# A change to a kernel

A Trainium2 kernel in raw Bass. Each change is traced through the code before it is run; then its result is given, and at the end why.

## The inputs

From the reference program:

~~~python
kernel_name = 'mk_audio_tower_d2_tok_audfeat768_r4_dc8526'
~~~

The reference program's inputs, by name, type and shape:

~~~text
x: float32 [16, 750, 192]
L0_tok_gamma: float32 [192]
L0_tok_beta: float32 [192]
L0_tok_w: float32 [192]
L0_tok_b: float32 [1]
L0_attn_log_lambda: float32 [192, 16]
L0_attn_Wd: float32 [192, 192]
L0_attn_bd: float32 [192]
L0_attn_WB: float32 [16, 192]
L0_attn_WC: float32 [16, 192]
L0_attn_Wout: float32 [192, 3072]
L0_attn_bout: float32 [192]
L0_ffn_gate_w: float32 [192, 16]
L0_ffn_gate_b: float32 [16]
L0_ffn_bias: float32 [16]
L0_ffn_Wu: float32 [16, 192, 128]
L0_ffn_bu: float32 [16, 128]
L0_ffn_Wg: float32 [16, 192, 128]
L0_ffn_bg: float32 [16, 128]
L0_ffn_Wd: float32 [16, 128, 192]
L0_ffn_bd: float32 [16, 192]
L0_ffn_sWu: float32 [192, 128]
L0_ffn_sbu: float32 [128]
L0_ffn_sWg: float32 [192, 128]
L0_ffn_sbg: float32 [128]
L0_ffn_sWd: float32 [128, 192]
L0_ffn_sbd: float32 [192]
L1_attn_w_qkv: float32 [576, 192]
L1_attn_b_qkv: float32 [576]
L1_attn_w_proj: float32 [192, 192]
L1_attn_b_proj: float32 [192]
L1_ffn_ln_w: float32 [192]
L1_ffn_w_router: float32 [192, 16]
L1_ffn_wi: float32 [16, 192, 768]
L1_ffn_wo: float32 [16, 768, 192]
~~~

## The kernel

This version passes the check below. Parts that the changes do not touch are left out, as marked.

~~~python
from contextlib import ExitStack
import concourse.bass as bass
from concourse import mybir
F32 = mybir.dt.float32
BF16 = mybir.dt.bfloat16
F32R = mybir.dt.float32r
I32 = mybir.dt.int32
U32 = mybir.dt.uint32
ALU = mybir.AluOpType
ACT = mybir.ActivationFunctionType
AX = mybir.AxisListType.X
NB, N_IN, D = 16, 750, 192
S = 525
# ... lines 14 to 21 left out
    def sem(name):
        mine.append(nc.alloc_semaphore(prefix + name))
        return mine[-1]
# ... lines 25 to 29 left out
class Steps:
    def __init__(self, eng, sem, per=0, turn=0):
        self.eng, self.sem, self.base, self.n, self.per = eng, sem, turn * per, 0, per
    def after(self, ins):
        ins.then_inc(self.sem, 1)
        self.n += 1
        self.eng.wait_ge(self.sem, self.base + self.n)
# ... lines 37 to 39 left out
    def wait(self, back=0):
        if self.n > back:
            self.eng.wait_ge(self.sem, self.base + (self.n - back))
# ... lines 43 to 52 left out
def token_selection(nc, x, gamma, beta, w, b0, score_d, h0):
    P, G = 125, N_IN // 125
    NP, RP, RS = NB // 2, 4, 2
    PER_S, PER_R = 3 + RSQRT_STEPS + 4, 3
    with ExitStack() as ctx:
        sb = lambda name, shape, dt=F32: ctx.enter_context(nc.sbuf_tensor("a_" + name, shape, dt))
        sem = semaphores(nc, ctx, "a_")
# ... lines 60 to 82 left out
        s_v, s_r = sem("s_v"), sem("s_r")
# ... lines 84 to 86 left out
        def _(sp):
# ... lines 88 to 95 left out
            for dst, src in ((gam, gamma), (bet, beta), (wr, w)):
                sp.dma_start(dst[:, :], src.rearrange("(a d) -> a d", a=1).broadcast_to([P, D])).then_inc(s_const, 16)
            sp.dma_start(bb[:, :], b0.rearrange("(a d) -> a d", a=1).broadcast_to([P, 1])).then_inc(s_const, 16)
# ... lines 99 to 227 left out
def at(turn, per, n):
    return turn * per + (CREDIT + n)
# ... lines 230 to 235 left out
def two_a_turn(eng, n, body):
    with eng.Fori(0, n // 2 - 1) as i:
        for k in range(2):
            body(i * 2 + k, i, k, 0)
    for k in range(2):
        body(n - 2 + k, n // 2 - 1, k, 1 + k)
def written_out(n, body):
    for c in range(n):
        body(c, c // 2, c % 2, max(0, c - (n - 3)))
CREDIT = 64
def ssm(nc, h0, loglam, wd, bd, wb, wc, wout, bout, ct_d, h1):
# ... lines 247 to 250 left out
    RING = 4
# ... lines 252 to 260 left out
        sb = lambda name, shape, dt=F32: ctx.enter_context(nc.sbuf_tensor("b_" + name, shape, dt))
        ps = lambda name, shape: ctx.enter_context(nc.psum_tensor("b_" + name, shape, F32))
        sem = semaphores(nc, ctx, "b_")
# ... lines 264 to 595 left out
            def body(b, i, k, first, last):
                for u in range(NU):
                    if u < NU - 2:
                        spread(b, k, u + 2)
                    elif not last:
                        spread(b + 1, 1 - k, u + 2 - NU)
                    if u >= LAG or not first:
                        project(b, u - LAG)
                    if u in FRONT_AT and not last:
                        front_pe(b + 1, i + k, 1 - k, FRONT_AT[u])
# ... lines 606 to 671 left out
def dense_experts(nc, h1, gate_w, gate_b, bias, wu, bu, wg, bg, wd, bd, swu, sbu, swg, sbg, swd, sbd, wt_d, h2):
    E, HID, G = 16, 128, 8
# ... lines 674 to 694 left out
        sem = semaphores(nc, ctx, "cw_")
# ... lines 696 to 726 left out
        sb = lambda name, shape, dt=F32: ctx.enter_context(nc.sbuf_tensor("c_" + name, shape, dt))
        ps = lambda name, shape: ctx.enter_context(nc.psum_tensor("c_" + name, shape, F32))
        sem = semaphores(nc, ctx, "c_")
# ... lines 730 to 754 left out
        s_w, s_id0, s_id, s_bn, s_bc, s_va, s_ro, s_go = (sem(n) for n in (
            "s_w", "s_id0", "s_id", "s_bn", "s_bc", "s_va", "s_ro", "s_go"))
# ... lines 757 to 794 left out
            def body(c, i, k, last):
                rows(c + 3)
                sp.wait_ge(s_out[k], i * 16)
                sp.dma_start(y[:, k, :, :], tiles(h1, c)).then_inc(s_y[k], 16)
                if last < 2:
                    weights(c + 1, range(len(GROUPS)))
                store(c, k)
# ... lines 802 to 831 left out
            def body(c, i, k, last):
                for e in range(EA):
                    r = (e + k) % 2
                    pool.wait_ge(s["hi"], at(c, EA, e + 1))
                    pool.wait_ge(s["dn"], at(c, EA, e - 1))
                    nc.gpsimd.tensor_tensor(ap[LO][:, r, :], ac[:, r, :], ap[HI][:, r, :].bitcast(F32), ALU.subtract)\
                        .then_inc(s["lo"], 1)
                    if e in XL_AT and last < 2:
                        x_low(c + 1, 1 - k, XL_AT[e])
# ... lines 841 to 1109 left out
def row_statistics(nc, st, go, rows, n, stats, mv, ve, rs, hh, nb_, eps, done):
# ... lines 1111 to 1114 left out
    st.eng.sem_inc(go, 1)
# ... lines 1116 to 1121 left out
MAGIC = 1.5 * 2.0 ** 23
NHD, HD, HG = 12, 16, 3
# ... lines 1124 to 1127 left out
def attention_inputs(nc, ctx0, h2, w_qkv, b_qkv, w_proj, xn_d, xt_d, v_d, qk_d, vq_d, K):
    v, a = nc.vector, nc.scalar
    with ExitStack() as ctx:
        sb = lambda name, shape, dt=F32: ctx.enter_context(nc.sbuf_tensor("d_" + name, shape, dt))
        sem = semaphores(nc, ctx, "d_")
# ... lines 1133 to 1143 left out
        s_w, s_v, s_v2, s_go, s_id0, s_id, s_all, s_t, s_tc, s_m0, s_gs = (sem(n) for n in (
# ... lines 1145 to 1152 left out
        def _(sp):
# ... lines 1154 to 1167 left out
            def turn(b, i, k, last):
# ... lines 1169 to 1175 left out
        def _(pool):
# ... lines 1177 to 1180 left out
            pool.memset(K["amax"][:, :], 0.0).then_inc(s_id0, 1)
# ... lines 1182 to 1188 left out
            pool.wait_ge(s_m0, 1)
            pool.partition_all_reduce(K["gmax"][:, 0:3], K["amax"][:, 0:3], 128, bass.bass_isa.ReduceOp.max)\
                .then_inc(s_all, 1)
# ... lines 1192 to 1194 left out
            def body(b, i, k, last):
                act.wait_ge(s["stat"], at(b, 1, 1))
                act.wait_ge(s["max"], at(b, 1, -1))
                act.wait_ge(s_out[k], i * 16)
                act.sem_inc(s_go, 1)
                for t in range(TT):
                    ins = act.activation(xn[:, k, t, :], h[:, k, t, :], ACT.Identity, bias=nb_[:, k, t:t + 1],
                                         scale=rs[:, k, t:t + 1])
                ins.then_inc(s["xn"], 1)
            two_a_turn(act, NB, body)
        @block.vector
        def _(dve):
# ... lines 1207 to 1217 left out
            def body(b, i, k, last):
                if last < 2:
                    stat(b + 1, i + k, 1 - k)
                dve.wait_ge(s["xn"], at(b, 1, 1))
                st = Steps(dve, s_mx, 1, b)
                st.after(v.tensor_reduce(m1[:, :], xn[:, k, :, :].rearrange("p t d -> p (t d)"), AX, ALU.max,
                                         apply_absolute_value=True))
                v.tensor_tensor(K["amax"][0:TP, 0:1], K["amax"][0:TP, 0:1], m1[:, :], ALU.max).then_inc(s["max"], 1)
                dve.wait_ge(s["max"], at(b, 1, 1))
                st.end()
# ... lines 1228 to 1230 left out
            st.counted(v.tensor_reduce(K["amax"][0:KC, 1:2], wq_n[:, :, :].rearrange("p r c -> p (r c)"), AX, ALU.max,
                                      apply_absolute_value=True))
            v.tensor_reduce(K["amax"][0:KC, 2:3], wp_n[:, :, :].rearrange("p r c -> p (r c)"), AX, ALU.max,
                            apply_absolute_value=True).then_inc(s_m0, 1)
            dve.wait_ge(s_all, 1)
# ... lines 1236 to 1238 left out
            st.after(v.tensor_scalar(wp_n[:, :, :], wp_n[:, :, :], K["inv"][0:KC, 2:3], MAGIC, ALU.mult, ALU.add))
            for r in range(2):
                st.after(v.tensor_scalar(wp_b[:, r, :, 0:HD], wp_n[:, r, :].rearrange("p (h d) -> p h d", d=HD),
                                         -MAGIC, None, ALU.add))
# ... lines 1243 to 1271 left out
    for again in range(2):
        with ExitStack() as ctx:
# ... lines 1274 to 1289 left out
            s_v, s_go, s_all, s_m0, s_k, s_gs = (sem(n) for n in ("s_v", "s_go", "s_all", "s_m0", "s_k", "s_gs"))
# ... lines 1291 to 1295 left out
            if again == 0:
                R = 8
                @block.sync
                def _(sp):
                    def body(b, i, k, last):
                        sp.wait_ge(s["xr"], at(b, 1, -1))
                        sp.sem_inc(s_gs, 1)
                        sp.dma_start(x[:, k, :], xn_d[b]).then_inc(s_x[k], 16)
# ... lines 1304 to 1312 left out
                    def turn(b, i, k, last):
# ... lines 1314 to 1316 left out
                    two_a_turn(sp, NB, turn)
# ... lines 1318 to 1321 left out
                def _(pool):
                    pool.wait_ge(s_m0, 1)
                    pool.partition_all_reduce(K["gmax"][:, 3:6], K["amax"][:, 3:6], 128, bass.bass_isa.ReduceOp.max)\
                        .then_inc(s_all, 1)
                @block.tensor
                def _(pe):
# ... lines 1328 to 1357 left out
                    two_a_turn(pe, NB, body)
                @block.scalar
                def _(act):
# ... lines 1361 to 1376 left out
                    two_a_turn(act, NB, body)
                @block.vector
                def _(dve):
# ... lines 1380 to 1382 left out
                    st0 = Steps(dve, s_k)
                    def integers(b, i, k):
                        dve.wait_ge(s_x[k], i * 16 + 16)
                        dve.wait_ge(s["xb"], at(b, 1, -1))
                        v.tensor_scalar(xr[:, k, :], x[:, k, :], K["inv"][0:TP, 0:1], MAGIC, ALU.mult, ALU.add)\
# ... lines 1388 to 1390 left out
                        v.tensor_scalar(xb[:, k, :], xr[:, k, :], -MAGIC, None, ALU.add).then_inc(s["xb"], 1)
                    integers(0, 0, 0)
                    def body(b, i, k, last):
                        PER = 5
                        st = Steps(dve, s_v, PER, b)
                        for r in range(6):
                            dve.wait_ge(s["y"], at(b, 6, r + 1))
                            v.tensor_reduce(mtq[:, r:r + 1], y[:, r % 2, :], AX, ALU.max,
                                            apply_absolute_value=True).then_inc(s["max"], 1)
# ... lines 1400 to 1415 left out
                        st.after(v.tensor_reduce(mt[0:TP, 2:3], vb[:, k, :, :].rearrange("p t d -> p (t d)"), AX,
                                                 ALU.max, apply_absolute_value=True))
                        dve.wait_ge(s["max"], at(b, 6, 6))
                        st.after(v.tensor_reduce(mt[:, 0:2], mtq[:, :].rearrange("p (a g) -> p a g", a=2), AX,
                                                 ALU.max))
                        st.after(v.tensor_tensor(K["amax"][:, 3:5], K["amax"][:, 3:5], mt[:, 0:2], ALU.max))
                        st.after(v.tensor_tensor(K["amax"][0:TP, 5:6], K["amax"][0:TP, 5:6], mt[0:TP, 2:3], ALU.max))
                        st.n += 1
                        dve.sem_inc(s_v, 1)
                        st.end()
                    two_a_turn(dve, NB, body)
                    dve.sem_inc(s_m0, 1)
                    dve.wait_ge(s_all, 1)
# ... lines 1429 to 1434 left out
                    st0.after(v.tensor_reduce(K["padc"][:, :], K["pad"][:, :, :].rearrange("p j i -> p (j i)"), AX,
# ... lines 1436 to 1440 left out
            else:
                @block.sync
                def _(sp):
# ... lines 1444 to 1450 left out
                    def turn(b, i, k, last):
# ... lines 1452 to 1462 left out
                    two_a_turn(sp, NB, turn)
# ... lines 1464 to 1467 left out
                def _(pool):
                    pool.memset(vq[:, :, :, :, :], 0.0).then_inc(s_m0, 1)
                @block.tensor
                def _(pe):
                    pe.sem_inc(s["qk"], CREDIT)
                    def body(b, i, k, last):
                        pe.wait_ge(s_x[k], i * 32 + 32)
                        for r in range(6):
                            pe.wait_ge(s["y"], at(b, 6, r - 2))
                            for lo, hi in CUT:
                                for c in range(KT):
                                    ins = pe.matmul(pQ[:, r % 3, OFF + lo:OFF + hi], K["wT"][:, c, r * 128:(r + 1) * 128],
                                                    xT[:, k, c, lo:hi], start=(c == 0), stop=(c == KT - 1))
                            ins.then_inc(s["qk"], 1)
                    two_a_turn(pe, NB, body)
                @block.scalar
                def _(act):
                    act.sem_inc(s["y"], CREDIT)
                    def body(b, i, k, last):
                        act.wait_ge(s["max"], at(b, 1, -1))
                        for r in range(6):
                            act.wait_ge(s["qk"], at(b, 6, r + 1))
                            act.activation(y[:, k, r, :], pQ[:, r % 3, OFF:OFF + S], ACT.Identity,
                                           bias=K["bqi"][:, r:r + 1], scale=K["cqi"][:, r // 3:r // 3 + 1])\
                                .then_inc(s["y"], 1)
                    two_a_turn(act, NB, body)
                @block.vector
                def _(dve):
                    for n in ("max", "vb", "xb", "q"):
                        dve.sem_inc(s[n], CREDIT)
                    dve.wait_ge(s_m0, 1)
                    def body(b, i, k, last):
                        dve.wait_ge(s_x[k], i * 32 + 32)
                        dve.wait_ge(s["xb"], at(b, 1, -1))
                        v.tensor_scalar(xr[:, k, :], vb[:, k, :, :].rearrange("p t d -> p (t d)"),
                                        K["inv"][0:TP, 5:6], MAGIC, ALU.mult, ALU.add).then_inc(s["vb"], 1)
# ... lines 1504 to 1506 left out
                        v.tensor_scalar(vq[:, k, :, :, 0:HD].rearrange("p t h d -> p (t h) d"),
                                        xr[:, k, :].rearrange("p (t d) -> p t d", d=HD), -MAGIC, None,
# ... lines 1509 to 1511 left out
                        v.tensor_scalar(qk[:, k, :, :], y[:, k, :, :], MAGIC, -MAGIC, ALU.add, ALU.add)\
# ... lines 1513 to 1515 left out
                    two_a_turn(dve, NB, body)
def attention(nc, h2, w_qkv, b_qkv, w_proj, b_proj, scratch, h3, until=9):
    with ExitStack() as ctx0:
        sb = lambda name, shape, dt=F32: ctx0.enter_context(nc.sbuf_tensor("k_" + name, shape, dt))
        K = {
# ... lines 1521 to 1523 left out
            "bv": sb("bv", [TP, D]), "amax": sb("amax", [128, 8]), "gmax": sb("gmax", [128, 8]),
            "sc": sb("sc", [128, 8]), "inv": sb("inv", [128, 8]), "cq": sb("cq", [128, 1]),
            "cqi": sb("cqi", [128, 2]), "co": sb("co", [128, 3]), "cs": sb("cs", [128, 1]), "csi": sb("csi", [128, 1]),
            "s_b": ctx0.enter_context(nc.semaphore("k_s_b")),
# ... lines 1528 to 1532 left out
QM, QR = 512, S - 512
NT = 17
ST = 20
def heads_apart(pool, sem, mask, n=1):
# ... lines 1537 to 1550 left out
def attention_heads(nc, scratch, K, b_proj, h2, h3):
# ... lines 1552 to 1554 left out
    with ExitStack() as ctx:
        sb = lambda name, shape, dt=F32: ctx.enter_context(nc.sbuf_tensor("g_" + name, shape, dt))
        sem = semaphores(nc, ctx, "g_")
        RING, NQ = 4, HG * NT
# ... lines 1559 to 1564 left out
        pS = ctx.enter_context(nc.psum_tensor("g_pS", [128, RING, 1024], F32))
        s_m0, s_all, s_v, s_go, s_i, s_k, s_qt = (sem(n) for n in (
            "s_m0", "s_all", "s_v", "s_go", "s_i", "s_k", "s_qt"))
        s_q = [sem(f"s_q{k}") for k in range(2)]
        s_o = [sem(f"s_o{k}") for k in range(2)]
# ... lines 1570 to 1575 left out
        def _(sp):
# ... lines 1577 to 1580 left out
            def turn(b, i, k, last):
# ... lines 1582 to 1585 left out
                sp.dma_start(scratch["st"][b].rearrange("p (a q) -> p a q", a=2), stt[:, k, :, 0:NS_]).then_inc(s_o[k], 16)
                sp.wait_ge(s_o[k], i * 144 + 16)
                rest = scratch["st"][b, 0:QR, :].rearrange("p (a g c) -> p a g c", a=2, g=HG)
                for j in range(4):
                    for a in range(2):
                        sp.dma_start(rest[:, a, :, 16 + j], stt[HP * j:HP * j + QR, k, a, NS_:NS_ + HG],
                                     allow_slow_non_contiguous=True).then_inc(s_o[k], 16)
            for k in range(2):
                load(k, 0, k)
            written_out(NB, turn)
            for k in range(2):
                sp.wait_ge(s_o[k], 144 * (NB // 2))
        @block.gpsimd
        def _(pool):
            pool.memset(low[:, :], 3.0e38).then_inc(s_i, 1)
            pool.memset(stt[:, :, 0, :], 0.0).then_inc(s_i, 1)
            pool.memset(stt[:, :, 1, :], 1.0e6).then_inc(s_i, 1)
            pool.memset(qt[:, :, :, :, :], 0.0).then_inc(s_i, 1)
            heads_apart(pool, s_k, mask)
            pool.wait_ge(s_k, 3)
            pool.wait_ge(s_i, 4)
            def body(b, i, k, last):
                pool.wait_ge(s_q[k], i * 16 + 16)
                pool.wait_ge(s["S"], at(b, NQ, -NQ))
                blocks(pool, qt[:, k, :, :, 0:QR], qk[:, k, 0:HG, QM:S], mask).then_inc(s_qt, 1)
                for q in range(NQ):
                    c = column(q)
                    pool.wait_ge(s["max"], at(b, NQ, q + 1))
                    if q == 0:
                        pool.wait_ge(s_o[k], i * 144)
                    pool.tensor_tensor(stt[:, k, 0, c:c + 1], raw[:, k, c:c + 1], K["cs"][:, 0:1],
                                       ALU.mult).then_inc(s["mn"], 1)
            pool.sem_inc(s["mn"], CREDIT)
            written_out(NB, body)
            pool.wait_ge(s_m0, 1)
            pool.partition_all_reduce(K["gmax"][:, 6:7], K["amax"][:, 6:7], 128, MAXR).then_inc(s_all, 1)
        @block.tensor
        def _(pe):
            pe.sem_inc(s["S"], CREDIT)
            def body(b, i, k, last):
                pe.wait_ge(s_q[k], i * 16 + 16)
                for q in range(NQ):
# ... lines 1628 to 1637 left out
                    for lo, hi in CUT:
                        ins = pe.matmul(pS[:, slot, OFF + lo:OFF + hi], mine, qk[at_, k, 3 + g, lo:hi],
                                        start=True, stop=True)
                    ins.then_inc(s["S"], 1)
            written_out(NB, body)
        @block.scalar
        def _(act):
            act.sem_inc(s["exp"], CREDIT)
            act.wait_ge(s_i, 4)
# ... lines 1647 to 1649 left out
            def body(b, i, k, last):
                act.wait_ge(s_o[k], i * 144)
                act.wait_ge(s["min"], at(b, 1, 0))
                for q in range(NQ):
                    c = column(q)
                    act.wait_ge(s["mn"], at(b, NQ, q + 1))
                    x = pS[:, q % RING, OFF:OFF + S]
                    nc.scalar.activation(x, x, ACT.Exp, bias=stt[:, k, 0, c:c + 1], scale=cs,
                                         accum_out=stt[:, k, 1, c:c + 1]).then_inc(s["exp"], 1)
            written_out(NB, body)
        @block.vector
        def _(dve):
            for n in ("max", "min"):
                dve.sem_inc(s[n], CREDIT)
            dve.wait_ge(s_i, 4)
            def lowest(b, k):
                st = Steps(dve, s_v, 1, b + 1)
                dve.wait_ge(s["exp"], at(b, NQ, NQ))
                st.after(v.tensor_reduce(m1[:, :], stt[:, k, 1, :], AX, ALU.min))
                v.tensor_tensor(low[:, :], low[:, :], m1[:, :], ALU.min).then_inc(s["min"], 1)
                dve.wait_ge(s["min"], at(b, 1, 2))
            def body(b, i, k, last):
                dve.wait_ge(s["mn"], at(b, NQ, -NQ))
                for q in range(NQ):
                    c = column(q)
                    dve.wait_ge(s["S"], at(b, NQ, q + 1))
                    v.tensor_reduce(raw[:, k, c:c + 1], pS[:, q % RING, OFF:OFF + S], AX, ALU.max, negate=True)\
                        .then_inc(s["max"], 1)
                    if q == 6:
                        lowest(b - 1, 1 - k)
            written_out(NB, body)
            lowest(NB - 1, 1)
            st = Steps(dve, s_go)
            v.reciprocal(K["amax"][:, 6:7], low[:, :]).then_inc(s_m0, 1)
            dve.wait_ge(s_all, 1)
            st2 = Steps(dve, s_v, 1, NB + 1)
            quant_scale(nc, st2, K["sc"][:, 6:7], K["inv"][:, 6:7], K["gmax"][:, 6:7])
    with ExitStack() as ctx:
        sb = lambda name, shape, dt=F32: ctx.enter_context(nc.sbuf_tensor("h_" + name, shape, dt))
        sem = semaphores(nc, ctx, "h_")
        TN = HG * NT // 3
# ... lines 1691 to 1693 left out
        qk = sb("qk", [128, 2, 6, S], BF16)
        kt = sb("kt", [128, 2, HG, 4, HP], BF16)
        qr = sb("qr", [128, 2, HG, 4, QR], BF16)
        mask = sb("mask", [128, 4], BF16)
        vq = sb("vq", [128, 2, 5, NHD, HP], BF16)
# ... lines 1699 to 1714 stand in the diff
        s = {n: sem("q_" + n) for n in ("A", "T", "qa", "kt", "qr", "S", "E", "P", "AV", "AVg", "ev", "R", "Er", "Pr", "Rv",
# ... lines 1716 to 1728 stand in the diff
            if n == TN - 1:
                eng.wait_ge(s["AVg"], at(b, HG, HG))
            else:
                eng.wait_ge(s["AV"], at(b, TN - 1, n + 1))
        @block.sync
        def _(sp):
            def load_qk(b, k):
                sp.wait_ge(s["S"], at(b, TN, -TN))
# ... lines 1737 to 1739 left out
            def load_v(b, k):
# ... lines 1741 to 1743 left out
                sp.dma_start(vq[:, k, 0:4, :, :].rearrange("p m h d -> p m (h d)"),
                             scratch["vq"][b, 0:QM, :].rearrange("(m p) c -> p m c", p=128)).then_inc(s_iv[k], 16)
                rest = scratch["vq"][b, QM:S, :].rearrange("p (g j d) -> p g j d", g=HG, j=4)
# ... lines 1747 to 1749 left out
            def turn(b, i, k, last):
# ... lines 1751 to 1756 left out
                sp.dma_start(scratch["o"][b], oT[:, k, :, :].rearrange("p g l -> p (g l)")).then_inc(s_o[k], 16)
            sp.dma_start(stt[:, :, :, :].rearrange("p b a q -> p b (a q)"), scratch["st"].rearrange("b p q -> p b q"))\
                .then_inc(s_st, 16)
            sp.wait_ge(s_i, 3)
# ... lines 1761 to 1767 stand in the diff
        def _(pool):
            for n in ("kt", "qr"):
                pool.sem_inc(s[n], CREDIT)
            pool.memset(vq[:, :, 4, :, :], 0.0).then_inc(s_i, 1)
            pool.memset(A[:, :, :, :, :], 0.0).then_inc(s_i, 1)
            pool.memset(kt[:, :, :, :, :], 0.0).then_inc(s_i, 1)
            heads_apart(pool, s_k, mask)
            pool.wait_ge(s_k, 3)
            pool.wait_ge(s_i, 3)
            def body(b, i, k, last):
                pool.wait_ge(s_in[k], i * 16 + 16)
                pool.wait_ge(s["S"], at(b, TN, -TN))
                pool.wait_ge(s["R"], at(b, HG, -HG))
# ... lines 1781 to 1787 stand in the diff
        def _(pe):
            for n in ("T", "S", "AV", "AVg", "R", "Rv"):
                pe.sem_inc(s[n], CREDIT)
            def transpose_rows(out, g):
# ... lines 1792 to 1796 left out
            def fill(b, i, k, n):
                pe.wait_ge(s["E"], at(b, TN, n - 1))
# ... lines 1799 to 1801 left out
                for p in range(3):
                    g, m, j = tile_of(3 * n + p)
                    into = pS[:, (n + k) % 2, p, :]
                    if m < 4:
                        at_ = slice(HP * j, HP * j + HD + 3)
                        ins = pe.matmul(into, qk[at_, k, HG + g, m * 128:(m + 1) * 128], qk[at_, k, g, 0:QM],
                                        start=True, stop=True)
                    else:
                        pe.wait_ge(s["kt"], at(b, 1, 1))
                        ins = pe.matmul(into, kt[:, k, g, :, :].rearrange("p j e -> p (j e)"), qk[:, k, g, 0:QM],
                                        start=True, stop=True)
                ins.then_inc(s["S"], 1)
            def combine(b, i, k, n):
                pe.wait_ge(s["P"], at(b, TN, n + 1))
                if n == 0:
                    pe.wait_ge(s_iv[k], i * 80 + 80)
                for p in range(3):
# ... lines 1819 to 1825 stand in the diff
                    else:
                        pe.matmul(pO[:, :], vq[:, k, m, 4 * g:4 * g + 4, :].rearrange("p j e -> p (j e)"), probs,
                                  start=False, stop=True, skip_group_check=True).then_inc(s["AVg"], 1)
                if n < TN - 1:
                    ins.then_inc(s["AV"], 1)
            def rest(b, k, g, rows):
# ... lines 1832 to 1838 left out
                ins = pe.matmul(pR[:, 16 * QR:W], kt[:, k, g, :, :].rearrange("p j e -> p (j e)"), qk[:, k, g, QM:S],
# ... lines 1840 to 1853 left out
            for g in range(HG):
                transpose_rows(pS[:, 0, g, :].bitcast(BF16), g).then_inc(s["T"], 1)
            fill(0, 0, 0, 0)
            def body(b, i, k, first, last):
                for n in range(TN):
                    if n + 1 < TN:
# ... lines 1860 to 1875 stand in the diff
            for n in ("E", "Er"):
                act.sem_inc(s[n], CREDIT)
            cs = act.alloc_register("h_cs")
            act.reg_load(cs, K["cs"][0:1, 0:1].bitcast(I32))
            act.preload_act_table_set("natural_log_exp_and_others")
            act.wait_ge(s_st, 16)
            nc.scalar.activation(ln[:, :, :], stt[:, :, 1, :], ACT.Ln, scale=K["sc"][:, 6:7]).then_inc(s_ln, 1)
# ... lines 1883 to 1897 stand in the diff
                dve.sem_inc(s[n], CREDIT)
            dve.wait_ge(s_i, 3)
            def constants(b):
                st = Steps(dve, s_v, 3, b)
                flat = A[:, :, :, :, :].rearrange("p g t j e -> p (g t j) e")
# ... lines 1903 to 1914 left out
                v.tensor_tensor(x, x, rows, ALU.add).then_inc(s["qa"], 1)
            def evacuate(b, i, k, g):
                dve.wait_ge(s["AVg"], at(b, HG, g + 1))
                if g == 0:
                    dve.wait_ge(s_o[k], i * 16)
# ... lines 1920 to 1933 stand in the diff
            v.tensor_scalar(ln[:, :, :], ln[:, :, :], K["csi"][:, 0:1], None, ALU.mult).then_inc(s_a, 1)
            dve.wait_ge(s_a, 2)
            constants(0)
            for g in range(HG):
                dve.wait_ge(s["T"], at(0, HG, g + 1))
# ... lines 1939 to 1951 stand in the diff
                            evacuate_rest(b - 1, 1 - k, 2)
                        if last < 2:
                            constants(b + 1)
                    if n - 1 in REST:
                        g = REST[n - 1]
# ... lines 1957 to 1960 left out
                        v.tensor_scalar(prr[:, :], exr[:, :], MAGIC, -MAGIC, ALU.add, ALU.add).then_inc(s["Pr"], 1)
                    if n - 1 in REST_AV:
                        evacuate_rest(b, k, REST_AV[n - 1])
                    if n in (9, 15):
                        largest(b, k, 0 if n == 9 else 1)
                    if n == 3 and not first:
                        largest(b - 1, 1 - k, 2)
            batches(dve, body)
# ... lines 1969 to 1975 stand in the diff
            st.after(v.tensor_tensor(K["gmax"][:, 7:8], K["gmax"][:, 7:8], K["co"][:, 0:1], ALU.mult))
            quant_scale(nc, st, K["sc"][:, 7:8], K["inv"][:, 7:8], K["gmax"][:, 7:8])
            st.after(v.tensor_tensor(K["co"][:, 1:2], K["co"][:, 0:1], K["inv"][:, 7:8], ALU.mult))
            st.after(v.tensor_tensor(K["co"][:, 2:3], K["sc"][:, 7:8], K["sc"][:, 2:3], ALU.mult))
    with ExitStack() as ctx:
        sb = lambda name, shape, dt=F32: ctx.enter_context(nc.sbuf_tensor("i_" + name, shape, dt))
        sem = semaphores(nc, ctx, "i_")
# ... lines 1983 to 1987 left out
        s_w, s_go, s_m = sem("s_w"), sem("s_go"), sem("s_m")
        s_in = [sem(f"s_in{k}") for k in range(2)]
        s_h = [sem(f"s_h{k}") for k in range(2)]
        s_o = [sem(f"s_o{k}") for k in range(2)]
# ... lines 1992 to 1995 left out
        def _(sp):
# ... lines 1997 to 2003 left out
            def turn(b, i, k, last):
# ... lines 2005 to 2008 left out
                sp.dma_start(rows(h3, b), y[:, k, :, :]).then_inc(s_o[k], 16)
            for k in range(2):
                load(k, 0, k)
            two_a_turn(sp, NB, turn)
            for k in range(2):
                sp.wait_ge(s_o[k], 16 * (NB // 2))
        @block.gpsimd
        def _(pool):
            pool.sem_inc(s["hb"], CREDIT)
            pool.memset(mg[:, :], MAGIC).then_inc(s_m, 1)
            pool.wait_ge(s_w, 16)
            def body(b, i, k, last):
                pool.wait_ge(s_h[k], i * 16 + 16)
                pool.wait_ge(s["y"], at(b, 1, -1))
                pool.tensor_tensor(hb[:, k, :, :], h[:, k, :, :],
                                   bp[:, :].rearrange("p (a d) -> p a d", a=1).broadcast_to([TP, TT, D]),
                                   ALU.add).then_inc(s["hb"], 1)
            two_a_turn(pool, NB, body)
        @block.scalar
        def _(act):
            act.sem_inc(s["rr"], CREDIT)
            act.wait_ge(s_m, 1)
            def body(b, i, k, last):
                act.wait_ge(s_in[k], i * 16 + 16)
                act.wait_ge(s["oq"], at(b, 1, -1))
                nc.scalar.activation(orr[:, k, :], o[:, k, :], ACT.Identity, bias=mg[:, 0:1],
                                     scale=K["co"][:, 1:2]).then_inc(s["rr"], 1)
            two_a_turn(act, NB, body)
        @block.tensor
        def _(pe):
            pe.sem_inc(s["Y"], CREDIT)
            def body(b, i, k, last):
                pe.wait_ge(s["oq"], at(b, 1, 1))
                pe.wait_ge(s["y"], at(b, 1, -1))
                for t in range(TT):
                    for g in range(HG):
                        ins = pe.matmul(pY[:, k, t // 2, t % 2 * D:(t % 2 + 1) * D], oq[:, k, g, t * TP:(t + 1) * TP],
                                        K["wpT"][:, g, :], start=(g == 0), stop=(g == HG - 1))
                ins.then_inc(s["Y"], 1)
            two_a_turn(pe, NB, body)
        @block.vector
        def _(dve):
            for n in ("oq", "y"):
                dve.sem_inc(s[n], CREDIT)
            def integers(b, i, k):
                dve.wait_ge(s["rr"], at(b, 1, 1))
                dve.wait_ge(s["Y"], at(b, 1, -1))
                v.tensor_scalar(oq[:, k, :, :].rearrange("p g l -> p (g l)"), orr[:, k, :], -MAGIC, None, ALU.add)\
                    .then_inc(s["oq"], 1)
            integers(0, 0, 0)
            def body(b, i, k, last):
# ... lines 2060 to 2063 left out
                dve.wait_ge(s_o[k], i * 16)
# ... lines 2065 to 2070 left out
            two_a_turn(dve, NB, body)
def switch_experts(nc, h3, ln_w, w_router, wi, wo, slot_x, slot_y, nrm_d, out):
    E, F, CAP = 16, 768, 64
    FT = F // 128
    NT = NB * TT
# ... lines 2076 to 2078 left out
    with ExitStack() as keep:
# ... lines 2080 to 2084 left out
        with ExitStack() as ctx:
# ... lines 2086 to 2100 left out
            eq, lg, ex, pr = (sb(n, [TP, TT, E]) for n in ("eq", "lg", "ex", "pr"))
            oh = sb("oh", [TP, TT, E], BF16)
            mx, first, sums, place, over, slot = (sb(n, [TP, TT]) for n in ("mx", "first", "sums", "place", "over", "slot"))
            sbase = sb("sbase", [TP, 1])
            to = sb("to", [TP, R, TT], U32)
# ... lines 2106 to 2108 left out
            s_z0, s_zero, s_w, s_i0, s_i, s_go, s_dv = (sem(n) for n in (
                "s_z0", "s_zero", "s_w", "s_i0", "s_i", "s_go", "s_dv"))
# ... lines 2111 to 2115 left out
            s = {n: sem("q_" + n) for n in ("stat", "xs", "nrm", "bas", "T", "xT", "L", "lg", "ex", "oh", "cum", "dest")}
# ... lines 2117 to 2129 left out
                def body(c, i, k, left):
                    if left >= R:
                        sp.wait_ge(s["stat"], at(c, 1, 1))
                        sp.sem_inc(s_go, 1)
                        sp.dma_start(base[:, bass.ds(c * TT + R * TT, TT), :],
                                     h3[bass.ds(c * S + R * S, S), :].rearrange("(t p) d -> p t d", p=TP))\
                            .then_inc(s_h[k], 16)
                    sp.wait_ge(s["nrm"], at(c, 1, 1))
                    sp.sem_inc(s_go, 1)
                    sp.dma_start(nrm_d[c], nx[:, k, :, :].rearrange("p t d -> p (t d)")).then_inc(s_kn[k], 16)
# ... lines 2140 to 2143 left out
            def _(pool):
# ... lines 2145 to 2151 left out
                pool.affine_select(out=ident[:, :], in_=ident[:, :], compare_op=ALU.not_equal, fill=1.0, base=0,
                                   pattern=[[-1, 128]], channel_multiplier=1).then_inc(s_i, 1)
                pool.wait_ge(s_i, 1)
                pool.affine_select(out=tri[:, :], in_=tri[:, :], compare_op=ALU.is_ge, fill=0.0, base=0,
                                   pattern=[[1, TP]], channel_multiplier=-1).then_inc(s_i, 1)
                last_slot = pool.to_reg(SLOTS - 1)
                pool.wait_ge(s_zero, 16 * (SLOTS * D // (128 * ZW)))
                def body(c, i, k, left):
                    pool.wait_ge(s["dest"], at(c, 1, 1))
                    pool.sem_inc(s_go, 1)
                    for t in range(TT):
                        pool.indirect_dma_start(slot_x, bass.IndirectOffsetOnAxis(ap=to[:, k, t:t + 1], axis=0),
                                                nx[:, k, t, :], None,
                                                bounds_check=last_slot, oob_is_err=False).then_inc(s_sc[k], 16)
# ... lines 2166 to 2185 left out
            def _(pe):
# ... lines 2187 to 2189 left out
                pe.wait_ge(s_i, 2)
                transposes(pe, 0, 0)
                logits(pe, 0)
                def body(c, i, k, left):
                    if left:
                        transposes(pe, c + 1, (k + 1) % R)
                    pe.wait_ge(s["oh"], at(c, 1, 1))
                    pe.wait_ge(s["dest"], at(c, 1, 0))
                    pe.matmul(pC[:, :, :], tri[:, :], oh[:, :, :], start=True, stop=False)
                    for d in range(1, TT):
                        ins = pe.matmul(pC[:, d:TT, :], ones[:, :], oh[:, 0:TT - d, :], start=False, stop=(d == TT - 1))
                    ins.then_inc(s["cum"], 1)
                    if left:
                        logits(pe, c + 1)
# ... lines 2204 to 2229 left out
            def _(act):
                for n in ("xs", "bas", "xT", "ex"):
# ... lines 2232 to 2236 left out
                def body(c, i, k, left):
                    if left:
                        copies_act(act, c + 1)
                    act.wait_ge(s["lg"], at(c, 1, 1))
                    nc.scalar.activation(ex[:, :, :], lg[:, :, :], ACT.Exp).then_inc(s["ex"], 1)
                    if left > 1:
                        rows_act(act, c + 2, k % 2)
                        base_act(act, c + 2, k % 2)
# ... lines 2245 to 2274 left out
            def _(dve):
# ... lines 2276 to 2278 left out
                dve.wait_ge(s_i, 2)
# ... lines 2280 to 2284 left out
                def body(c, i, k, left):
# ... lines 2286 to 2288 left out
                    st.after(v.tensor_reduce(mx[:, :], pL[:, :, :], AX, ALU.max))
# ... lines 2290 to 2294 left out
                    st.after(v.tensor_reduce(first[:, :], eq[:, :, :], AX, ALU.max))
                    v.tensor_tensor(oh[:, :, :], eq[:, :, :], wide(first), ALU.is_equal).then_inc(s["oh"], 1)
                    st.after(v.tensor_scalar(slot[:, :], first[:, :], -float(NB * CAP), float(E * NB * CAP),
# ... lines 2298 to 2302 left out
                    st.after(v.tensor_tensor(pr[:, :, :], pC[:, :, :], oh[:, :, :], ALU.mult))
                    st.after(v.tensor_reduce(place[:, :], pr[:, :, :], AX, ALU.add))
# ... lines 2305 to 2313 left out
                    dve.wait_ge(s["ex"], at(c, 1, 1))
                    st.after(v.tensor_reduce(sums[:, :], ex[:, :, :], AX, ALU.add))
# ... lines 2316 to 2321 left out
        with ExitStack() as ctx:
# ... lines 2323 to 2345 left out
            s_go = sem("s_go")
            s = {n: sem("q_" + n) for n in ("T", "xh", "xl", "H", "hh", "hl", "Y", "y")}
            block = ctx.enter_context(nc.Block())
            def chunks(eng, body):
                with eng.Fori(0, NTURN - 1) as i:
# ... lines 2351 to 2372 left out
                def body(c, i, j, last):
                    if not last or j + XR < CB:
                        sp.wait_ge(s["T"], at(c, 1, 1))
                        sp.sem_inc(s_go, 1)
                        rows(c + XR, j % XR)
                    sp.wait_ge(s["y"], at(c, 1, 1))
                    sp.sem_inc(s_go, 1)
                    sp.dma_start(slot_y[bass.ds(c * CS, CS), :].rearrange("(p t) d -> p t d", p=128),
                                 yr[:, j % 2, :, :]).then_inc(s_y[j % 2], 16)
                    if j % CE == CE - 1 and not last:
                        weights(i * 2 + (2 + j // CE))
# ... lines 2384 to 2427 left out
                def body(c, i, j, last):
                    if not last or j + 2 < CB:
                        transposes(c + 2, i + (j + 2) // CB, (j + 2) % CB)
                    if not last or j + 1 < CB:
                        hidden(c + 1, i + (j + 1) // CB, (j + 1) % CB)
                    result(c, i, j)
# ... lines 2434 to 2458 left out
                def body(c, i, j, last):
                    if not last or j + 2 < CB:
                        columns(c + 2, i + (j + 2) // CB, (j + 2) % CB)
                    if not last or j + 1 < CB:
                        relu(c + 1, i + (j + 1) // CB, (j + 1) % CB)
                    if j % CE == 1 and not (last and j > CE):
                        act.wait_ge(s["Y"], at(c, 1, -1))
                        split_weights(i * 2 + (j // CE + 1), 1 - j // CE)
# ... lines 2467 to 2502 left out
                def body(c, i, j, last):
                    if not last or j + 2 < CB:
                        columns(c + 2, i + (j + 2) // CB, (j + 2) % CB)
                    if not last or j + 1 < CB:
                        relu(c + 1, i + (j + 1) // CB, (j + 1) % CB)
                    dve.wait_ge(s["Y"], at(c, 1, 1))
                    dve.wait_ge(s_y[j % 2], i * (16 * CE) + 16 * (j // 2))
                    v.tensor_copy(yr[:, j % 2, :, :], pY[:, j % 2, :, D:2 * D]).then_inc(s_yl, 1)
                    dve.wait_ge(s_yl, c + 1)
                    v.tensor_tensor(yr[:, j % 2, :, :], pY[:, j % 2, :, 0:D], yr[:, j % 2, :, :], ALU.add)\
                        .then_inc(s["y"], 1)
# ... lines 2514 to 2526 left out
                def body(c, i, k, left):
                    act.wait_ge(s_sum, at(c, 1, 1 - GR))
                    act.sem_inc(s_go, 1)
                    act.dma_start(got[:, k, :, :].rearrange("p t d -> p (t d)"), nrm_d[c]).then_inc(s_n[k], 16)
# ... lines 2531 to 2535 left out
                def body(c, i, k, left):
                    pool.wait_ge(s_n[k], i * 16 + 16)
                    pool.wait_ge(s_at, at(c, 1, 1))
                    pool.sem_inc(s_go, 1)
                    for t in range(TT):
                        pool.indirect_dma_start(got[:, k, t, :], None, slot_y,
                                                bass.IndirectOffsetOnAxis(ap=at_[:, k, t:t + 1], axis=0),
                                                bounds_check=last_slot, oob_is_err=False).then_inc(s_g[k], 16)
# ... lines 2544 to 2568 left out
                def body(c, i, k, left):
                    sp.wait_ge(s_sum, at(c, 1, 1))
                    sp.sem_inc(s_go, 1)
                    sp.dma_start(out[c].rearrange("(t p) d -> p t d", p=TP), base[:, bass.ds(c * TT, TT), :])\
                        .then_inc(s_out, 16)
# ... lines 2574 to 2619 left out
~~~

## The check

Each version is built for the chip and then run in the instruction-level simulator with its race detector on. The run must end, and the outputs must be finite and agree with the reference within bounds. A version can fail by a data race, a semaphore race, a deadlock, NaN or inf, wrong values, a read of memory that it has not written, or a refusal by the build. The simulator fills memory that was never written with NaN and refuses most reads of bytes that still belong to an earlier tile.

## Change 1, to the kernel above

~~~diff
--- before.py
+++ after.py
@@ -1699,16 +1699,17 @@
         stt = sb("stt", [128, NB, 2, NS_])
         ln, r1 = sb("ln", [128, NB, NS_]), sb("r1", [128, NS_])
         A = sb("A", [128, HG, 5, 4, HP], BF16)
-        ex = sb("ex", [128, 2, 3 * QM])
-        pr = sb("pr", [128, 2, 3 * QM], BF16)
+        BEHIND, EXR, PRR = 3, 3, 4
+        ex = sb("ex", [128, EXR, 3 * QM])
+        pr = sb("pr", [128, PRR, 3 * QM], BF16)
         exr, prr = sb("exr", [128, W]), sb("prr", [128, W], BF16)
         oT = sb("oT", [128, 2, HG, S])
-        om = sb("om", [128, 1])
+        om = sb("om", [128, NB * HG])
         pS = ctx.enter_context(nc.psum_tensor("h_pS", [128, 2, 3, QM], F32))
         pO = ctx.enter_context(nc.psum_tensor("h_pO", [128, QM], F32))
         pR = ctx.enter_context(nc.psum_tensor("h_pR", [128, QM], F32))
-        s_m0, s_all, s_v, s_go, s_i, s_k, s_om, s_st, s_ln, s_a = (sem(n) for n in (
-            "s_m0", "s_all", "s_v", "s_go", "s_i", "s_k", "s_om", "s_st", "s_ln", "s_a"))
+        s_m0, s_all, s_v, s_go, s_i, s_k, s_st, s_ln, s_a = (sem(n) for n in (
+            "s_m0", "s_all", "s_v", "s_go", "s_i", "s_k", "s_st", "s_ln", "s_a"))
         s_in = [sem(f"s_in{k}") for k in range(2)]
         s_iv = [sem(f"s_iv{k}") for k in range(2)]
         s_o = [sem(f"s_o{k}") for k in range(2)]
@@ -1716,13 +1717,8 @@
                                         "rev", "om")}
         block = ctx.enter_context(nc.Block())
         def batches(eng, body):
-            for k in range(2):
-                body(k, 0, k, k == 0, 0)
-            with eng.Fori(1, NB // 2 - 1) as i:
-                for k in range(2):
-                    body(i * 2 + k, i, k, False, 0)
-            for k in range(2):
-                body(NB - 2 + k, NB // 2 - 1, k, False, 1 + k)
+            for b in range(NB):
+                body(b, b // 2, b % 2, b == 0, max(0, b - (NB - 3)))
         def wait_combined(eng, b, n):
             if n < 0:
                 b, n = b - 1, n + TN
@@ -1761,7 +1757,7 @@
             for k in range(2):
                 load_qk(k, k)
                 load_v(k, k)
-            two_a_turn(sp, NB, turn)
+            written_out(NB, turn)
             for k in range(2):
                 sp.wait_ge(s_o[k], 16 * (NB // 2))
         @block.gpsimd
@@ -1781,7 +1777,7 @@
                 blocks(pool, kt[:, k, :, :, 0:QR], qk[:, k, HG:2 * HG, QM:S], mask).then_inc(s["kt"], 1)
                 pool.wait_ge(s["qa"], at(b, HG, HG))
                 blocks(pool, qr[:, k, :, :, :], qk[:, k, 0:HG, QM:S], mask).then_inc(s["qr"], 1)
-            two_a_turn(pool, NB, body)
+            written_out(NB, body)
             pool.wait_ge(s_m0, 1)
             pool.partition_all_reduce(K["gmax"][:, 7:8], K["amax"][:, 7:8], 128, MAXR).then_inc(s_all, 1)
         @block.tensor
@@ -1819,7 +1815,7 @@
                     g, m, j = tile_of(3 * n + p)
                     if (m, j) == (0, 0):
                         pe.wait_ge(s["ev"], at(b, HG, g))
-                    probs = pr[:, (n + k) % 2, p * QM:(p + 1) * QM]
+                    probs = pr[:, (b * TN + n) % PRR, p * QM:(p + 1) * QM]
                     if m < 4:
                         ins = pe.matmul(pO[HP * j:HP * j + HP, :], vq[:, k, m, 4 * g + j, :], probs,
                                         start=(m == 0), stop=False, skip_group_check=True)
@@ -1860,16 +1856,16 @@
                         fill(b, i, k, n + 1)
                     elif last < 2:
                         fill(b + 1, i + k, 1 - k, 0)
-                    if n >= 2:
-                        combine(b, i, k, n - 2)
+                    if n >= BEHIND:
+                        combine(b, i, k, n - BEHIND)
                     elif not first:
-                        combine(b - 1, i + k - 1, 1 - k, TN + n - 2)
+                        combine(b - 1, i + k - 1, 1 - k, TN + n - BEHIND)
                     if n in REST:
                         rest(b, k, REST[n], last < 2)
                     if n in REST_AV:
                         rest_combine(b, k, REST_AV[n])
             batches(pe, body)
-            for n in range(TN - 2, TN):
+            for n in range(TN - BEHIND, TN):
                 combine(NB - 1, NB // 2 - 1, 1, n)
         @block.scalar
         def _(act):
@@ -1883,15 +1879,15 @@
             def body(b, i, k, last):
                 for n in range(TN):
                     act.wait_ge(s["S"], at(b, TN, n + 1))
-                    act.wait_ge(s["P"], at(b, TN, n - 1))
-                    nc.scalar.activation(ex[:, (n + k) % 2, :], pS[:, (n + k) % 2, :, :].rearrange("p t l -> p (t l)"),
+                    act.wait_ge(s["P"], at(b, TN, n + 1 - EXR))
+                    nc.scalar.activation(ex[:, (b * TN + n) % EXR, :], pS[:, (n + k) % 2, :, :].rearrange("p t l -> p (t l)"),
                                          ACT.Exp, scale=cs).then_inc(s["E"], 1)
                     if n - 1 in REST:
                         g = REST[n - 1]
                         act.wait_ge(s["R"], at(b, HG, g + 1))
                         act.wait_ge(s["Pr"], at(b, HG, g))
                         nc.scalar.activation(exr[:, :], pR[:, 0:W], ACT.Exp, scale=cs).then_inc(s["Er"], 1)
-            two_a_turn(act, NB, body)
+            written_out(NB, body)
         @block.vector
         def _(dve):
             for n in ("A", "qa", "P", "Pr", "ev", "rev", "om"):
@@ -1920,14 +1916,15 @@
                 v.tensor_copy(oT[:, k, g, 0:QM], pO[:, :]).then_inc(s["ev"], 1)
             def evacuate_rest(b, k, g):
                 dve.wait_ge(s["Rv"], at(b, HG, g + 1))
+                if g == 0:
+                    dve.wait_ge(s_o[k], b // 2 * 16)
                 v.tensor_copy(oT[:, k, g, QM:S], pR[:, RO:RO + QR]).then_inc(s["rev"], 1)
             def largest(b, k, g):
                 dve.wait_ge(s["ev"], at(b, HG, g + 1))
                 dve.wait_ge(s["rev"], at(b, HG, g + 1))
-                v.tensor_reduce(om[:, :], oT[:, k, g, :], AX, ALU.max, apply_absolute_value=True).then_inc(s_om, 1)
-                dve.wait_ge(s_om, b * HG + (g + 1))
-                v.tensor_tensor(K["amax"][:, 7:8], K["amax"][:, 7:8], om[:, :], ALU.max).then_inc(s["om"], 1)
-                dve.wait_ge(s["om"], at(b, HG, g + 1))
+                c = b * HG + g
+                v.tensor_reduce(om[:, c:c + 1], oT[:, k, g, :], AX, ALU.max, apply_absolute_value=True)\
+                    .then_inc(s["om"], 1)
             dve.wait_ge(s_ln, 1)
             v.tensor_tensor(ln[:, :, :], stt[:, :, 0, :], ln[:, :, :], ALU.subtract).then_inc(s_a, 1)
             dve.wait_ge(s_a, 1)
@@ -1939,13 +1936,15 @@
                 add_rows(0, 0, 0, g, pS[:, 0, g, :].bitcast(BF16)[:, 0:S])
             def body(b, i, k, first, last):
                 for n in range(TN):
-                    if n == 1 and not first:
+                    if n == BEHIND - 1 and not first:
                         evacuate(b - 1, i + k - 1, 1 - k, 2)
-                    if n in (7, 13):
-                        evacuate(b, i, k, 0 if n == 7 else 1)
+                    if n in (5 + BEHIND, 11 + BEHIND):
+                        evacuate(b, i, k, 0 if n == 5 + BEHIND else 1)
                     dve.wait_ge(s["E"], at(b, TN, n + 1))
-                    wait_combined(dve, b, n - 2)
-                    v.tensor_scalar(pr[:, (n + k) % 2, :], ex[:, (n + k) % 2, :], MAGIC, -MAGIC, ALU.add, ALU.add)\
+                    if n >= PRR or not first:
+                        wait_combined(dve, b, n - PRR)
+                    v.tensor_scalar(pr[:, (b * TN + n) % PRR, :], ex[:, (b * TN + n) % EXR, :], MAGIC, -MAGIC, ALU.add,
+                                    ALU.add)\
                         .then_inc(s["P"], 1)
                     if n == 0:
                         if not first:
@@ -1969,7 +1968,8 @@
             evacuate_rest(NB - 1, 1, 2)
             evacuate(NB - 1, NB // 2 - 1, 1, 2)
             largest(NB - 1, 1, 2)
-            dve.sem_inc(s_m0, 1)
+            dve.wait_ge(s["om"], at(NB - 1, HG, HG))
+            v.tensor_reduce(K["amax"][:, 7:8], om[:, :], AX, ALU.max).then_inc(s_m0, 1)
             dve.wait_ge(s_all, 1)
             st = Steps(dve, s_v, 3, NB)
             st.after(v.tensor_tensor(K["co"][:, 0:1], K["sc"][:, 6:7], K["sc"][:, 5:6], ALU.mult))
~~~

### Trace

1. The diff, hunk by hunk.
- Allocation: `ex` goes from 2 to 3 slots of 1536 fp32, `pr` from 2 to 4 slots of bf16, `om` from 1 to 48 columns; semaphore `s_om` is gone.
- `batches`: a plain Python loop over 16 batches.
- SP and Pool: `two_a_turn` becomes `written_out`.
- `combine`: `pr` index `(b * TN + n) % PRR`.
- PE body and tail: lag `BEHIND` = 3 in place of 2.
- ACT: `ex` index mod 3, wait on `P` at `n + 1 - EXR`, loop written out.
- `evacuate_rest` gains a wait on `s_o[k]`; `largest` writes one `om` column and increments `s["om"]` only.
- DVE body: evacuations at n = 2, 8, 14; `pr`/`ex` indices and the combine wait change.
- Tail: one reduce of `om` into `K["amax"][:, 7:8]`, incrementing `s_m0`.

2. Do the loop arguments survive? Old `batches` gave b=0 (first, last 0), b=14 last 1, b=15 last 2. New `max(0, b - 13)` gives 0 up to 13, then 1 and 2; `i = b // 2`, `k = b % 2`. `written_out` gives the same for n=16. `i + k - 1` for batch b-1: b=5 gives 2+1-1=2=4//2; b=6 gives 3-1=2=5//2. Equal.

3. Score slots in PSUM. `pS` still uses `(n + k) % 2`. TN = 51//3 = 17, odd, so the parity of b*17+n is that of k+n. `fill` waits on `E` at `n - 1`, so tile n-2 has been read before its slot is rewritten. The banks are 6 + 1 + 1 = 8, unchanged.

4. Ring `ex`, three slots. ACT at global tile t waits for P count t-2, so tiles 0..t-3 are converted; the slot was last used by t-3. b=0, n=0: wait 62, met by the credit of 64. b=1, n=0: t=17, slot 2, last user t=14; wait 64+15, so tiles 0..14 are done. b=15, n=16: t=271, slot 1, wait 64+269, covering 268. The DVE read uses the same index and waits for E count t+1. The ring closes with nothing to spare and nothing missing.

5. Ring `pr`, four slots. DVE at t must follow combine t-4.
- b=0, n=0..3: skipped, and the slots have no earlier user.
- b=0, n=4: `wait_combined(dve, 0, 0)` waits for AV at 65, the increment of combine 0.
- b=1, n=0: n=-4 becomes b=0, n=13: AV 64+14.
- b=1, n=3: n=-1 becomes 16, waiting for `AVg` at(0,3,3)=67, the group-closing matmul of tile 50, the last of combine 16.
- Is `ins` for AV ever not the last matmul? The closing m=4 tiles are 16 (n=5, p=1), 33 (n=11, p=0), 50 (n=16, p=2). Only n=16 ends on one, and it uses `AVg`. PE matmuls complete in program order according to the Trainium skill's TensorE page, so AV covers the m=4 reads too.

6. PE order with lag 3. Step 0 of batch b≥1 runs combine(b-1, 14), step 1 runs 15, step 2 runs 16, step 3 runs combine(b, 0). The tail runs 14, 15, 16 of batch 15. Each combine appears once, in order, and waits for P at n+1.

7. Can the evacuations deadlock? Group 0 ends in tile 16, combine 5, PE step 8. DVE evacuates group 0 at n=8, before P 8. PE at step 8 first runs fill 9, which needs E through tile 7; ACT needs only old P counts for that. Combine 5 needs P through 5, p=1 increments `AVg`, DVE copies, `ev` rises, and p=2 (tile 17, m=j=0) passes its wait for `ev` at g=1. Group 1: tile 33, combine 11, PE step 14, DVE n=14, the same shape. Group 2: combine 16 at PE step 2 of the next batch, DVE n=2; combine(b, 0) at step 3 waits for `ev` at(b,3,0), satisfied by then. The DVE combine waits before those points (n=7 waits combine 3, PE step 6) look only backwards. No cycle.

8. Interplay with the rest blocks. DVE at evacuation N needs PE past its steps up to N-1. A `rest_combine` at step m ≤ N-1 would need Pr, which DVE issues at REST+1; that is at most N-1 whenever REST comes before its REST_AV. The dictionaries are in lines left out, so only this shape can be stated. A related question: `pe.wait_ge(s_iv[k], i * 80 + 80)` sits in `combine` n=0, now at step 3. A `rest_combine` at step 2 would read `vq` before it, if it has no wait of its own. The deciding dictionary is not printed; nothing printed puts a REST_AV at step 2.

9. Does `oT` get overwritten too early? The store of batch b-2 was guarded by the `s_o` wait in `evacuate` g=0, now one step later. A rest copy at n=7 would now precede it. The new `dve.wait_ge(s_o[k], b // 2 * 16)` in `evacuate_rest` guards it: b=2 waits 16, one store on `s_o[0]`. That store is in SP turn 0 and needs only batch 0 results, whose last `largest` is at n=3 of batch 1. No wait on the future.

10. `largest` with its self-waits gone. Inputs: `ev` and `rev` at g+1 are awaited, so both copies into `oT[:, k, g, :]` have landed. At n=3, group 2 of b-1 was evacuated at n=2, its rest at n=0; at n=9 and 15 the evacuations were at 8 and 14. Outputs: column b*3+g, 0..47, each written once, so no write collides. The old write to `amax` is gone, and with it the wait it needed. Rewriting `oT[:, k]` two batches later follows the reduce on the same in-order queue, with many completions awaited between.

11. Tail. `dve.wait_ge(s["om"], at(NB - 1, HG, HG))` = 45+64+3 = 112 = credit 64 + 48 increments, so every column is complete. The reduce of [128,48] into [128,1] gives the same maximum; the absolute values are nonnegative and column 7 started at 0. `s_m0` rises on its completion, and Pool waits for it before the all-reduce. Any other reader of `s["om"]` sees unchanged counts.

12. Space and legality. Growth is 6144 + 6144 + 188 bytes per partition; the visible tensors of this scope come to roughly 80 KiB, far from 208 KiB. Operands are SBUF fp32 and bf16 with the same forms as before. No printed line still uses `s_om`.

13. Weighing. The riskiest new access is the DVE write of `pr` slot (b*17+n)%4 against the PE read of four tiles earlier, closed by `wait_combined(dve, b, n - PRR)`. The new `oT` order is closed by the added `s_o` wait. What remains open is the unprinted placement of the rest blocks. The forecast is a pass.

Verdict before the run: it passes the check (chance of passing: 88 in 100).

### Result

The version passed the check. It also gave the right result on a Trainium2 chip.

## Why change 1 passed

A near version failed with a data race:

~~~text
RaceCondition: Single-core race (core 0)
WRITE(h_oT) without proper synchronization with prior op READ(h_oT) that updates h_s_o1 to 112, but this WRITE only waited on h_s_o1 >= 96 since its last clear or decrement (1632 increments before that are not counted). The prior op is SDMA packets on HWDGE queue of SP (qSPDynamicHW) engines 0,1,2,3,4,5,6,7,8,9,10,11,12,13,14,15 (#812 on engine 0).
Prior Instruction I-32996 :  SP DMACopy out=[dt.float32@dram_o_set+2620800:[[1575, 128], [1, 1575]]] in=[dt.float32@h_oT_set+1575:[[3150, 128], [1, 1575]]] queue=qSPDynamicHW mode=Copy oob_is_err=True cce_op=AluOpType.bypass single_packet=False ant_dge_precooked=True  update:S[h_s_o1]+=16
[cut]
~~~

From that version to this one:

~~~diff
--- before.py
+++ after.py
@@ -1917,4 +1917,6 @@
             def evacuate_rest(b, k, g):
                 dve.wait_ge(s["Rv"], at(b, HG, g + 1))
+                if g == 0:
+                    dve.wait_ge(s_o[k], b // 2 * 16)
                 v.tensor_copy(oT[:, k, g, QM:S], pR[:, RO:RO + QR]).then_inc(s["rev"], 1)
             def largest(b, k, g):
~~~

`oT` has two slots, so batch b may overwrite slot k only after the store of batch b-2 has finished reading it. Before the change the wait on `s_o[k]` in `evacuate` at g == 0 ran at n == 7. With `BEHIND` = 3 it runs at `5 + BEHIND` = 8, so a first rest copy can come ahead of it on VectorE.

The near version shows this. Its unfinished reader is the store at DRAM offset 2620800 = 13 × 128 × 1575, batch 13, reading the half at +1575, k = 1. That store raises `h_s_o1` to 112. The write had waited only for 96, the value `evacuate` asks in batch 13 (6 × 16). The message does not print the writer; likely it is batch 15's `v.tensor_copy(oT[:, k, g, QM:S], ...)`.

The added `dve.wait_ge(s_o[k], b // 2 * 16)` asks 7 × 16 = 112 there. The DMA page supplies the rule: only the full increment of 16 shows that a DMA is finished. The old order protected this copy in the passing kernel.

The new `pr` ring holds through `wait_combined(dve, b, n - PRR)`, the `ex` ring through `at(b, TN, n + 1 - EXR)`, and the 48 `om` columns through the wait for 112 on `s["om"]`.

The trace in hindsight. The forecast was right. Step 9 decided it: it found that `evacuate` now waits one step later and that "The new `dve.wait_ge(s_o[k], b // 2 * 16)` in `evacuate_rest` guards it". The near run confirms the exposure. Recounted: `ex` wait 62 at the first tile and 64+269 at tile 271; `pr` waits AV 65 and 78 and AVg 67; `om` 45+67 = 112; growth 6144+6144+188 bytes. Steps 8 and 9 rested on unprinted lines: the rest block dictionaries, including the guess of "a rest copy at n=7". The pass settles for this version the open doubts of step 8, the rest blocks' deadlock shape and the `s_iv` wait that moved to step 3.

To carry over. When a pipeline lag moves a step that carries a buffer's reuse wait, list every writer of that buffer and check that the earliest one still comes after a wait for the old reader's full count.
